# A change to a kernel

A Trainium2 kernel in raw Bass. Each change is traced through the code before it is run; then its result is given, and at the end why.

## The inputs

From the reference program:

~~~python
kernel_name = 'mk_macaron_d2_jaxref_r8_ed6a13'
~~~

The reference program's inputs, by name, type and shape:

~~~text
L0_attn_x: float32 [4, 256, 256]
L0_attn_Wq: float32 [2048, 256]
L0_attn_Wk: float32 [512, 256]
L0_attn_Wv: float32 [512, 256]
L0_attn_Wo: float32 [256, 2048]
L0_ffn_w_gate_up: float32 [2048, 256]
L0_ffn_w_down: float32 [256, 1024]
L1_attn_W_qkv: float32 [768, 256]
L1_attn_W_o: float32 [256, 256]
L1_ffn_gate_w: float32 [8, 256]
L1_ffn_w_gate: float32 [8, 256, 176]
L1_ffn_w_up: float32 [8, 256, 176]
L1_ffn_w_down: float32 [8, 176, 256]
L1_ffn_sw_gate: float32 [256, 704]
L1_ffn_sw_up: float32 [256, 704]
L1_ffn_sw_down: float32 [704, 256]
L1_ffn_shared_gate_w: float32 [256, 1]
~~~

## The kernel

This version passes the check below. Parts that the changes do not touch are left out, as marked.

~~~python
import math
from contextlib import ExitStack
import concourse.bass as bass
from concourse import mybir
P = 128
D = 256
KD = D // P
NB = 4
S = 256
TOK = NB * S
TT = TOK // P
HALF = TOK // 2
TPH = HALF // P
UPH = 2
INTER = 1024
JF = INTER // P
E, I_EXP, I_SH = 8, 176, 704
JM = -(-(E * I_EXP + I_SH) // P)
GATES = E + 1
GLU = 3 * D
H0, KV0 = 16, 4
GRP = H0 // KV0
SC0 = P ** -0.5
NS0 = 2 * H0
RU = KV0 + H0
# ... lines 26 to 30 left out
EPS = 1e-5
SX = 2.0 ** 6
SW = 2.0 ** 10
SH = 2.0 ** 5
SQ = 2.0 ** 4
SP = 2.0 ** 10
SR = 2.0 ** 8
A_N, B_N, C_N, D_N = GLU + D, 4 * D, GLU, D
F32, F16, BF16 = mybir.dt.float32, mybir.dt.float16, mybir.dt.bfloat16
ALU = mybir.AluOpType
ACT = mybir.ActivationFunctionType
AX = mybir.AxisListType
PASSES = ((0, 0), (0, 1), (1, 0))
def macaron(nc, x_in, wa_in, wb_in, wc_in, wd_in, wg_in, rope0_in, rope1_in, mask_in, idf_in,
# ... lines 45 to 47 left out
    with ctx:
        def sb(name, shape, dt):
            return ctx.enter_context(nc.sbuf_tensor(name, shape, dt))
        def sem(name):
            return ctx.enter_context(nc.semaphore(name))
        WA = sb("WA", [P, A_N * (JF + 1)], F32)
        WB = sb("WB", [P, B_N * (JF + 1)], F32)
        WC = sb("WC", [P, C_N * (JM + 1)], F32)
        WD = WB[:, 0:D_N * 9]
        WA16 = WA[:, 0:A_N * JF].bitcast(F16).rearrange("p (c s n) -> p c s n", c=JF, s=2)
# ... lines 58 to 60 left out
        WGR = sb("WGR", [P, KD, 16], F32)
        WGS = sb("WGS", [P, 2, KD, 16], F16)
        X = sb("X", [P, TT, D], F32)
        XT = sb("XT", [P, 2, KD, TOK], F16)
        XN = sb("XN", [P, 2, 2, D], F32)
        BST = sb("BST", [P, NB, 2, 6], F32)
        MV = sb("MV", [P, NB, 2, 2], F32)
        RSTD = sb("RSTD", [P, NB, 2, 2], F32)
        NHALF = sb("NHALF", [P, 2], F32)
# ... lines 70 to 73 left out
        KVR = sb("KVR", [P, NK0 + 2 * TT * KV0 * P], F16)
        KT0 = KVR[:, 0:NK0].rearrange("p (s g t) -> p s g t", s=2, g=KV0)
        V0 = KVR[:, NK0:].rearrange("p (s t n) -> p s t n", s=2, t=TT)
        KZ1 = KVR[:, 0:H1 * HALF].rearrange("p (h t) -> p h t", h=H1)
        QT1 = KVR[:, H1 * HALF:].rearrange("p (h t) -> p h t", t=HALF)
        ARENA = sb("ARENA", [P, 3584], F32)
# ... lines 80 to 83 left out
        HH = ARENA[:, 0:1024].bitcast(F16).rearrange("p (a s n) -> p a s n", a=2, s=2)
# ... lines 85 to 87 left out
        RC = ARENA[:, 2048:2560].rearrange("p (a t e f) -> p a t e f", a=2, t=TPH, e=E)
        RL = ARENA[:, 2560:2624].rearrange("p (t n) -> p t n", t=TPH)
        RE = ARENA[:, 2624:3136].rearrange("p (a t n) -> p a t n", a=8, t=TPH)
        CMB = sb("CMB", [P, TPH, P], F16)
        CBT = sb("CBT", [P, 2, HALF], F16)
        ST = sb("ST", [P, 2, 4, 2], F32)
# ... lines 94 to 99 left out
        MASK = sb("MASK", [P, P], BF16)
        IDH = sb("IDH", [P, P], F16)
        IDB = sb("IDB", [P, P], BF16)
        IDF = sb("IDF", [P, P], F32)
        ZERO = sb("ZERO", [P, P], F16)
        SWT = sb("SWT", [P, 1], F32)
        LNSP = sb("LNSP", [P, 1], F32)
        TRI = sb("TRI", [P, E, E], F32)
        SEL = sb("SEL", [P, JM * P], F16)
        PS = ctx.enter_context(nc.psum_tensor("PS", [P, 8, 512], F32))
        GATE, UP, COMB = (4, 7), 5, 6
        QB, OB = 4, 7
# ... lines 112 to 131 left out
        v_in, v_hi, v_lo = sem("v_in"), sem("v_hi"), sem("v_lo")
# ... lines 133 to 144 left out
        def after(eng, semaphore, count):
            if not isinstance(count, int) or count > 0:
                eng.wait_ge(semaphore, count)
        TILES = [JF, JF, JM, JM]
        STEPS = [0, 2 * JF, 4 * JF, 4 * JF + 2 * JM, 4 * JF + 4 * JM]
        GLU_TURN, GLU_OF = [0, 2, 3, 6], [0, 2, 3, 5]
        Y_SCALE = [0.5 / (SH * SW), 1.0 / (SQ * SW), 0.5 / (SH * SW), 0.5 / (SH * SW), 1.0 / (SQ * SW),
                   0.5 / (SH * SW)]
        TURNS = [(n, h) for n in range(5) for h in range(2)] + [(5, 0), (6, 0), (5, 1), (6, 1)]
        NORMS = [t for t in TURNS if t[0] != 5]
        ROUTED = [(3, 0), (3, 1), (6, 0), (6, 1)]
        def turn_count(n, u):
            return UPH * TURNS.index((n, u // UPH)) + u % UPH
        def norm_count(n, u):
            return UPH * NORMS.index((n, u // UPH)) + u % UPH
        def steps_before(f, hf):
            return STEPS[f] + hf * TILES[f]
        def y_ready(eng, phase, u):
            hf = u // UPH
            if phase in GLU_OF:
                f = GLU_OF.index(phase)
                eng.wait_ge(down_done, steps_before(f, hf) + TILES[f])
            elif phase == 1:
                eng.wait_ge(proj_done, NS0 * hf + NS0 - 1 + u % UPH)
            else:
                eng.wait_ge(proj1_done, u + 1)
        def weights(f):
            return WA16 if f < 2 else WC16
        def y_tiles(u):
            return PS[:, u, :].rearrange("p (t n) -> p t n", t=2)
        def split_a(j):
            return j, WA[:, ds((j + 1) * A_N, A_N)], WA16[:, j, 0, :], WA16[:, j, 1, :], 1
        def split_b(j):
            raw = WB[:, ds((j + 1) * B_N, B_N)].rearrange("p (h n) -> p h n", h=2)
            return JF + j, raw, WB16[:, ds(2 * j, 2), 0, :], WB16[:, ds(2 * j, 2), 1, :], 1
        def split_c(number, c):
            return number, WC[:, ds((c + 1) * C_N, C_N)], WC16[:, c, 0, :], WC16[:, c, 1, :], 1
        def split_d(j):
            return 3 * JF + 2 * j + 1, WD[:, ds((j + 1) * D_N, D_N)], WD16[:, j, 0, :], WD16[:, j, 1, :], 2
        W_ALL = 5 * JF + 1
        def share(x, i):
            if len(x.shape) == 3:
                return x[:, i, :]
            n = x.shape[1] // 2
            return x[:, i * n:(i + 1) * n]
        def wait_split(eng, count):
            eng.wait_ge(w_lo, count)
            eng.wait_ge(w_lo_pool, count)
        def splits(f, hf, j):
            if (f, hf) == (0, 0):
                return [] if isinstance(j, int) and j >= JF - 2 else [split_a(j + 2)]
            if (f, hf) == (0, 1):
                return [split_b(j)]
            if (f, hf) == (1, 0):
                return [split_c(2 * JF + j, j)]
            if (f, hf) == (1, 1):
                return [split_c(3 * JF + 2 * j, JF + j), split_d(j)]
            if (f, hf) == (2, 0) and isinstance(j, int) and j == 0:
                return [split_c(W_ALL - 1, JM - 1)]
            return []
        HOSTED = {(0, 0): (0, 1), (0, 1): (1, 0), (1, 0): (2, 1), (1, 1): (3, 0), (2, 0): (3, 1),
                  (2, 1): (4, 0), (3, 0): (6, 1), (3, 1): None}
        def run_glu(eng, f, hf, step, side):
            first = 5 if HOSTED[f, hf] in ROUTED else 3
            for j in range(first):
                step(f, hf, j, j % 2)
                side(f, hf, j)
            pairs = (TILES[f] - 1) // 2 - ((f, hf) == (0, 0))
            with eng.Fori((first - 1) // 2, pairs) as pair:
                for e in range(2):
                    step(f, hf, 2 * pair + 1 + e, 1 - e)
            for j in range(2 * pairs + 1, TILES[f]):
                step(f, hf, j, j % 2)
        def lagged(i, x, k, n):
            if isinstance(i, int) and not 0 <= 4 * i + x - k < 4 * n:
                return None
            return (i - 1 if x < k else i), (x - k) % 4
        P0, P1 = H0 // 2, H1 // 4
        N_CONST = 3
        ROUTE_STEPS = 14
        def half_of(q, hf):
            return slice(hf * HALF, (hf + 1) * HALF)
        def odd_bank(hf):
            return 2 * (1 - hf)
        @block.sync
        def _(sp):
            x3 = x_in.rearrange("b (t p) d -> p (b t) d", p=P)
            o3 = out.rearrange("b (t p) d -> p (b t) d", p=P)
            sp.dma_start(X[:, 0:TPH, :], x3[:, 0:TPH, :]).then_inc(dma_x[0], 16)
            sp.dma_start(WA[:, A_N:2 * A_N], wa_in[:, 0:A_N]).then_inc(dma_a[0], 16)
            sp.dma_start(WA[:, 2 * A_N:3 * A_N], wa_in[:, A_N:2 * A_N]).then_inc(dma_a[1], 16)
            sp.dma_start(X[:, TPH:, :], x3[:, TPH:, :]).then_inc(dma_x[1], 16)
            sp.dma_start(WA[:, 3 * A_N:4 * A_N], wa_in[:, 2 * A_N:3 * A_N]).then_inc(dma_a[2], 16)
            sp.dma_start(WA[:, 4 * A_N:5 * A_N], wa_in[:, 3 * A_N:4 * A_N]).then_inc(dma_a[3], 16)
            sp.dma_start(WA[:, 5 * A_N:], wa_in[:, 4 * A_N:]).then_inc(dma_a[4], 16)
            sp.dma_start(WB[:, B_N:], wb_in).then_inc(dma_b[0], 16)
            sp.dma_start(WC[:, C_N:9 * C_N], wc_in[:, 0:8 * C_N]).then_inc(dma_c[0], 16)
            sp.dma_start(WC[:, 9 * C_N:], wc_in[:, 8 * C_N:]).then_inc(dma_c[1], 16)
            sp.wait_ge(proj_done, 2 * NS0)
            sp.dma_start(WD[:, D_N:], wd_in).then_inc(dma_d, 16)
            for u in range(NB):
                sp.wait_ge(x_sum, 5 * NB + u + 1)
                sp.dma_start(o3[:, 2 * u:2 * u + 2, :], X[:, 2 * u:2 * u + 2, :]).then_inc(dma_out, 16)
            sp.wait_ge(dma_out, 16 * NB)
        @block.gpsimd
        def _(pool):
# ... lines 251 to 255 left out
            pl.memset(CMB[:, :, :], 0.0).then_inc(zeroed, 1)
            pl.memset(SWT[:, :], SW).then_inc(zeroed, 1)
            pool.wait_ge(zeroed, 6)
            pl.dma_start(SEL[0:32, :], sel_in).then_inc(dma_sel, 16)
            def turn(n, hf):
                for u in range(UPH * hf, UPH * hf + UPH):
                    c = norm_count(n, u)
                    pool.wait_ge(bn_done, 2 * c + 2)
                    pl.tensor_scalar(RSTD[:, u, 0, :], MV[:, u, :, 1], SX ** -2, EPS * SX ** -2,
                                     ALU.mult, ALU.add).then_inc(var_scaled, 1)
                    pool.wait_ge(var_scaled, c + 1)
                    pl.tensor_tensor(RSTD[:, u, 1, :], RSTD[:, u, 0, :], NHALF[:, :],
                                     ALU.pow).then_inc(rstd_done, 1)
            def split(c, raw, hi, lo, back):
                r = share(raw, 1)
                pool.wait_ge(w_hi, c + 1)
                pl.tensor_tensor(r, r, SWT[:, :].broadcast_to(list(r.shape)), ALU.mult).then_inc(w_scaled, 1)
                pool.wait_ge(w_scaled, c + 1)
                pl.tensor_tensor(share(lo, 1), r, share(hi, 1), ALU.subtract).then_inc(w_lo_pool, 1)
            def glu_step(f, hf, j, a):
                for x in splits(f, hf, j):
                    split(*x)
            def glu_side(f, hf, j):
                if j == 0:
                    turn(*HOSTED[f, hf])
            def rope_sine(r, a):
                pool.wait_ge(rope_swap, 2 * r + 2)
                t2 = T2[:, a, :].rearrange("p (b t) -> p b t", b=2)
                pl.tensor_tensor(t2, t2, ROPE0[:, 1:2, :].broadcast_to([P, 2, S]), ALU.mult).then_inc(rope_sin, 1)
            def rope_add(r, a):
                pool.wait_ge(rope_cos, r + 1)
                pool.wait_ge(rope_sin, r + 1)
                after(pool, rope_lo, r)
                pl.tensor_tensor(T3[:, :], T1[:, a, :], T2[:, a, :], ALU.add).then_inc(rope_sum, 1)
            def step0(hf, p, x):
                st, r = NS0 * hf + 4 * p + x, RU * hf + KV0 + 2 * p
                more, before = not (isinstance(p, int) and p == P0 - 1), not (isinstance(p, int) and p == 0)
                if x == 0 and before:
                    rope_add(r + 1, 1)
                if x == 2 and more:
                    rope_add(r + 2, 0)
                pool.wait_ge(recip_done, st + 1)
                pr = PR0[:, x % 2, :].rearrange("p (q k) -> p q k", q=2)
                rs = ST[:, x % 2, 3, :].rearrange("p (q k) -> p q k", k=1)
                pl.tensor_tensor(pr, pr, rs.broadcast_to([P, 2, S]), ALU.mult).then_inc(norm_done, 1)
                if x % 2 and more:
                    rope_sine(r + 2 + x // 2, x // 2)
            def attention0(hf, n, th):
                for i in range(KV0):
                    rope_sine(RU * hf + i, i % 2)
                    rope_add(RU * hf + i, i % 2)
                turn(n, th)
                for i in range(2):
                    rope_sine(RU * hf + KV0 + i, i % 2)
                    rope_add(RU * hf + KV0 + i, i % 2)
                for x in range(4):
                    step0(hf, 0, x)
                with pool.Fori(1, P0 - 1) as p:
                    for x in range(4):
                        step0(hf, p, x)
                for x in range(4):
                    step0(hf, P0 - 1, x)
            def attention1(hf, n, th):
                for i in range(TPH):
# ... lines 320 to 325 left out
                    pool.wait_ge(qk1_hi, 2 * t + 2)
                    q4 = QK1[:, a, 0:H1, :].rearrange("p h (c s n) -> p h c s n", c=2, s=2)
                    k4 = QK1[:, a, H1:, :].rearrange("p h (s c n) -> p h s c n", c=2, s=2)
                    pl.tensor_tensor(q4[:, :, :, 1, :], t4[:, 0:H1].broadcast_to([P, H1, 2, DH1]),
                                     q4[:, :, :, 0, :], ALU.subtract).then_inc(qk1_lo, 1)
                    pl.tensor_tensor(k4[:, :, 1, :, :], t4[:, H1:].broadcast_to([P, H1, 2, DH1]),
                                     k4[:, :, 0, :, :], ALU.subtract).then_inc(qk1_lo, 1)
                    if i == 1:
                        turn(n, th)
            split(*split_a(0))
            turn(0, 0)
            split(*split_a(1))
            run_glu(pool, 0, 0, glu_step, glu_side)
            run_glu(pool, 0, 1, glu_step, glu_side)
            pool.wait_ge(dma_const, 16 * N_CONST)
            attention0(0, 1, 1)
            attention0(1, 2, 0)
            run_glu(pool, 1, 0, glu_step, glu_side)
            run_glu(pool, 1, 1, glu_step, glu_side)
            run_glu(pool, 2, 0, glu_step, lambda f, hf, j: None)
# ... lines 346 to 363 left out
        def _(act):
# ... lines 365 to 370 left out
            def split(c, raw, hi, lo, back):
                after(act, w_lo, c - back + 1)
                after(act, w_lo_pool, c - back + 1)
                sc.activation(hi, raw, ACT.Copy, scale=SW).then_inc(w_hi, 1)
            def turn_high(n, hf):
                for u in range(UPH * hf, UPH * hf + UPH):
                    act.wait_ge(turned, turn_count(n, u) + 1)
                    sc.activation(XT[:, 0, :, u * S:(u + 1) * S],
                                  PS[:, u, :].rearrange("p (k t) -> p k t", k=KD), ACT.Copy).then_inc(turned_hi, 1)
            def routing(n, hf):
                m = ROUTED.index((n, hf))
                act.wait_ge(route, ROUTE_STEPS * m + 2)
                sc.activation(RE[:, 1, :, 0:E], RE[:, 0, :, 0:E], ACT.Exp).then_inc(route_act, 1)
                sc.activation(RE[:, 1, :, E:GATES], RL[:, :, E:GATES], ACT.Tanh, scale=0.5).then_inc(route_act, 1)
            def glu_step(f, hf, j, a):
                st = steps_before(f, hf) + j
# ... lines 387 to 389 left out
                after(act, gated, st)
                sc.activation(T1[:, 0, :], PS[:, GATE[a], :], ACT.Tanh, scale=0.5 / (SX * SW)).then_inc(tanh_done, 1)
                for x in splits(f, hf, j):
                    split(*x)
# ... lines 394 to 397 left out
                after(act, down_done, st if isinstance(j, int) and j == 0 else st - 1)
                sc.activation(HH[:, a, 0, :], T3[:, :], ACT.Copy).then_inc(hid_hi, 1)
            def glu_side(f, hf, j):
                t = HOSTED[f, hf]
                if t and j == 2:
                    turn_high(*t)
                if t in ROUTED and j == 3:
                    routing(*t)
            def rope_swapped(r, bank, a):
                act.wait_ge(rope_in, r + 1)
                after(act, rope_sum, r - 1)
                lo, hi = slice(0, P // 2), slice(P // 2, P)
                sc.activation(T2[lo, a, :], PS[hi, bank, :], ACT.Copy).then_inc(rope_swap, 1)
                sc.activation(T2[hi, a, :], PS[lo, bank, :], ACT.Copy).then_inc(rope_swap, 1)
            def rope_high(r, hi):
                act.wait_ge(rope_sum, r + 1)
                sc.activation(hi, T3[:, :], ACT.Copy).then_inc(rope_hi, 1)
            def step0(hf, p, x):
                st, r = NS0 * hf + 4 * p + x, RU * hf + KV0 + 2 * p
                more, before = not (isinstance(p, int) and p >= P0 - 1), not (isinstance(p, int) and p in (0, P0))
                if lagged(p, x, 2, P0):
                    act.wait_ge(pt_done, st - 1)
                    after(act, pv_done, st - 3)
                    bank = odd_bank(hf) + 1 if x % 2 else 6
                    sc.activation(PT0[:, x % 2, 0, :], PS[:, bank, :], ACT.Copy, scale=SP).then_inc(pt_hi, 1)
                if lagged(p, x, 0, P0):
                    act.wait_ge(shift_done, st + 1)
                    bank = odd_bank(hf) if x % 2 else 5
                    for qt in range(2):
                        sc.activation(PR0[:, x % 2, qt * S:(qt + 1) * S], PS[:, bank, qt * S:(qt + 1) * S],
                                      ACT.Exp, bias=ST[:, x % 2, 1, qt:qt + 1], scale=SC0 / SQ ** 2,
                                      accum_out=ST[:, x % 2, 2, qt:qt + 1]).then_inc(exp_done, 1)
                if lagged(p, x, 3, P0):
                    act.wait_ge(pv_done, st - 2)
                    sc.activation(OT0[:, 1 - x % 2, 0, :], PS[:, OB, 0:S], ACT.Copy, scale=1 / SP).then_inc(ot_hi, 1)
                if x % 2 and more:
                    rope_swapped(r + 2 + x // 2, QB, x // 2)
                if x == 0 and before:
                    act.wait_ge(scores, st)
                    rope_high(r + 1, QT0[:, 1, 0, :])
                if x == 2 and more:
                    act.wait_ge(scores, st)
                    rope_high(r + 2, QT0[:, 0, 0, :])
            def attention0(hf, n, th):
                r = RU * hf
                for i in range(KV0):
                    rope_swapped(r + i, QB + i % 2, i % 2)
                    if i:
                        rope_high(r + i - 1, KT0[:, 0, i - 1, :])
                    if hf:
                        step0(0, P0, i) if i < 3 else None
                rope_high(r + KV0 - 1, KT0[:, 0, KV0 - 1, :])
                for i in range(TPH):
                    t = TPH * hf + i
                    act.wait_ge(v_in, t + 1)
                    sc.activation(V0[:, 0, t, :], PS[:, 6 + i % 2, :], ACT.Copy, scale=SQ / (SX * SW)).then_inc(v_hi, 1)
                turn_high(n, th)
                for i in range(2):
                    rope_swapped(r + KV0 + i, QB + i, i)
                for i in range(2):
                    rope_high(r + KV0 + i, QT0[:, i, 0, :])
                for x in range(4):
                    step0(hf, 0, x)
                with act.Fori(1, P0 - 1) as p:
                    for x in range(4):
                        step0(hf, p, x)
                for x in range(4):
                    step0(hf, P0 - 1, x)
            def copies1(hf, i):
                t = TPH * hf + i
                act.wait_ge(qk1_turned, t + 1)
                q = PS[:, 6, :].bitcast(F16).rearrange("p (h t) -> p h t", t=P)
                k = PS[P // 2:, 7, :].bitcast(F16).rearrange("p (h t) -> p h t", t=P)
                after(act, pv1_done, NG1 * hf)
                sc.activation(QT1[:, :, i * P:(i + 1) * P], q, ACT.Copy).then_inc(q1_copied, 1)
                act.wait_ge(kz_zero, 2)
                act.wait_ge(k1_copied, t + 1)
                sc.activation(KZ1.rearrange("p (h e) t -> p h e t", e=2)[P // 2:, :, 1, i * P:(i + 1) * P], k,
                              ACT.Copy).then_inc(q1_copied, 1)
            def step1(hf, p, q):
                g = NG1 * hf + 4 * p + q
                if lagged(p, q, 2, P1):
                    act.wait_ge(pt1_done, g - 1)
                    after(act, pv1_done, g - 3)
                    sc.activation(PT1[:, q % 2, 0, :], PS[:, 6:8, :].rearrange("p a n -> p (a n)")[:, 0:768],
                                  ACT.Copy).then_inc(pt1_hi, 1)
                if lagged(p, q, 0, P1):
                    act.wait_ge(shifted1, g + 1)
                    bank = 4 if q % 2 else 2 * hf
                    sc.activation(PR1[:, q % 2, :].rearrange("p (b n) -> p b n", b=2),
                                  PS[:, bank:bank + 2, 0:384], ACT.Exp, bias=LNSP[:, :],
                                  scale=SC1 / SQ ** 2).then_inc(exp1_done, 1)
            def attention1(hf, n, th):
                for i in range(TPH):
                    t, a = TPH * hf + i, i % 2
                    act.wait_ge(v1_in, t + 1)
                    sc.activation(VB1[:, 0, t, :, 0:DH1], PS[:, 4 + a, 0:D].rearrange("p (h n) -> p h n", n=DH1),
                                  ACT.Copy, scale=SQ / (SX * SW)).then_inc(v1_hi, 1)
                    act.wait_ge(rope1_sum, t + 1)
                    if i >= 2:
# ... lines 498 to 501 left out
                    sc.activation(q4[:, :, :, 0, :], t4[:, 0:H1].broadcast_to([P, H1, 2, DH1]),
                                  ACT.Copy).then_inc(qk1_hi, 1)
                    sc.activation(k4[:, :, 0, :, :], t4[:, H1:].broadcast_to([P, H1, 2, DH1]),
                                  ACT.Copy).then_inc(qk1_hi, 1)
                    if i:
                        copies1(hf, i - 1)
# ... lines 508 to 522 left out
            act.wait_ge(dma_wg, 16)
            sc.activation(WGS[:, 0, :, :], WGR[:, :, :], ACT.Copy, scale=SW).then_inc(wg_hi, 1)
            act.wait_ge(dma_a[1], 16)
            split(*split_a(1))
# ... lines 527 to 546 left out
        def _(dve):
            v = nc.vector
            def split(c, raw, hi, lo, back):
                dve.wait_ge(w_hi, c + 1)
                v.scalar_tensor_tensor(share(lo, 0), share(raw, 0), SW, share(hi, 0), ALU.mult,
                                       ALU.subtract).then_inc(w_lo, 1)
            def add_phase(phase, u):
                y_ready(dve, phase, u)
                v.scalar_tensor_tensor(X[:, 2 * u:2 * u + 2, :], y_tiles(u), Y_SCALE[phase],
                                       X[:, 2 * u:2 * u + 2, :], ALU.mult, ALU.add).then_inc(x_sum, 1)
            def turn_stats(n, hf):
                phase = n - 1 if n < 5 else 4
                for u in range(UPH * hf, UPH * hf + UPH):
                    c = norm_count(n, u)
                    if n:
                        add_phase(phase, u)
                        dve.wait_ge(x_sum, phase * NB + u + 1)
                    else:
                        dve.wait_ge(dma_x[hf], 16)
                    for t in range(2):
                        v.bn_stats(BST[:, u, t, :], X[:, 2 * u + t, :]).then_inc(bn_half, 1)
                    dve.wait_ge(bn_half, 2 * c + 2)
                    for t in range(2):
                        v.bn_aggr(MV[:, u, t, :], BST[:, u, t, :]).then_inc(bn_done, 1)
            def turn_norm(n, hf):
                for u in range(UPH * hf, UPH * hf + UPH):
                    dve.wait_ge(rstd_done, norm_count(n, u) + 1)
                    for t in range(2):
                        v.tensor_scalar(XN[:, u % 2, t, :], X[:, 2 * u + t, :], MV[:, u, t, 0:1],
                                        RSTD[:, u, 1, t:t + 1], ALU.subtract, ALU.mult).then_inc(xn_done, 1)
            def turn_low(n, hf):
                for u in range(UPH * hf, UPH * hf + UPH):
                    dve.wait_ge(turned_hi, turn_count(n, u) + 1)
                    v.tensor_tensor(XT[:, 1, :, u * S:(u + 1) * S], PS[:, u, :].rearrange("p (k t) -> p k t", k=KD),
                                    XT[:, 0, :, u * S:(u + 1) * S], ALU.subtract).then_inc(turned_lo, 1)
            made = [0]
            def link(ins):
                made[0] += 1
                ins.then_inc(route, 1)
                dve.wait_ge(route, made[0])
            def per_expert(x):
                return x.broadcast_to([P, TPH, E])
# ... lines 589 to 618 left out
            def routing_turned(n, hf):
                dve.wait_ge(cmb_turned, ROUTED.index((n, hf)) + 1)
                v.tensor_copy(CBT[:, hf, :], PS[:, 2 * hf + 1, 0:HALF // 2].bitcast(F16)).then_inc(cbt_done, 1)
# ... lines 622 to 641 left out
            def glu_side(f, hf, j):
                t = HOSTED[f, hf]
                if t is None:
                    if j == 1:
                        add_phase(5, 0)
                        add_phase(5, 1)
                    return
                if j < 3:
                    (turn_stats, turn_norm, turn_low)[j](*t)
                if t in ROUTED and j >= 3:
                    (routing_ranks, routing_weights)[j - 3](*t)
            def glu(f, hf):
                run_glu(dve, f, hf, glu_step, glu_side)
                if HOSTED[f, hf] in ROUTED:
                    routing_turned(*HOSTED[f, hf])
            def rope_cosine(r, bank, a):
                dve.wait_ge(rope_swap, 2 * r + 2)
                after(dve, rope_sum, r - 1)
                v.tensor_tensor(T1[:, a, :].rearrange("p (b t) -> p b t", b=2),
                                PS[:, bank, :].rearrange("p (b t) -> p b t", b=2),
                                ROPE0[:, 0:1, :].broadcast_to([P, 2, S]), ALU.mult).then_inc(rope_cos, 1)
            def rope_low(r, lo, hi):
                dve.wait_ge(rope_hi, r + 1)
                v.tensor_tensor(lo, T3[:, :], hi, ALU.subtract).then_inc(rope_lo, 1)
            def step0(hf, p, x):
                st, r = NS0 * hf + 4 * p + x, RU * hf + KV0 + 2 * p
                more, before = not (isinstance(p, int) and p >= P0 - 1), not (isinstance(p, int) and p in (0, P0))
                if lagged(p, x, 0, P0):
                    dve.wait_ge(scores, st + 1)
                    bank = odd_bank(hf) if x % 2 else 5
                    v.tensor_reduce(ST[:, x % 2, 0, :], PS[:, bank, :].rearrange("p (q k) -> p q k", q=2),
                                    AX.X, ALU.max).then_inc(max_done, 1)
                    dve.wait_ge(max_done, st + 1)
                    v.tensor_scalar(ST[:, x % 2, 1, :], ST[:, x % 2, 0, :], -SC0 / SQ ** 2, None,
                                    ALU.mult).then_inc(shift_done, 1)
                if x == 0 and before:
                    rope_cosine(r + 1, QB, 1)
                if x == 2 and more:
                    rope_cosine(r + 2, QB, 0)
                if x == 1 and before:
                    rope_low(r + 1, QT0[:, 1, 1, :], QT0[:, 1, 0, :])
                if x == 3 and more:
                    rope_low(r + 2, QT0[:, 0, 1, :], QT0[:, 0, 0, :])
                if lagged(p, x, 2, P0):
                    dve.wait_ge(pt_hi, st - 1)
                    bank = odd_bank(hf) + 1 if x % 2 else 6
                    v.scalar_tensor_tensor(PT0[:, x % 2, 1, :], PS[:, bank, :], SP, PT0[:, x % 2, 0, :], ALU.mult,
                                           ALU.subtract).then_inc(pt_lo, 1)
                if lagged(p, x, 0, P0):
                    dve.wait_ge(exp_done, 2 * st + 2)
                    v.reciprocal(ST[:, x % 2, 3, :], ST[:, x % 2, 2, :]).then_inc(recip_done, 1)
                if lagged(p, x, 3, P0):
                    dve.wait_ge(ot_hi, st - 2)
                    v.scalar_tensor_tensor(OT0[:, 1 - x % 2, 1, :], PS[:, OB, 0:S], 1 / SP, OT0[:, 1 - x % 2, 0, :],
                                           ALU.mult, ALU.subtract).then_inc(ot_lo, 1)
            def attention0(hf, n, th):
                r = RU * hf
                for i in range(KV0):
                    rope_cosine(r + i, QB + i % 2, i % 2)
                    if i:
                        rope_low(r + i - 1, KT0[:, 1, i - 1, :], KT0[:, 0, i - 1, :])
                    if hf:
                        step0(0, P0, i) if i < 3 else None
                rope_low(r + KV0 - 1, KT0[:, 1, KV0 - 1, :], KT0[:, 0, KV0 - 1, :])
                for i in range(TPH):
                    t = TPH * hf + i
                    dve.wait_ge(v_hi, t + 1)
                    v.scalar_tensor_tensor(V0[:, 1, t, :], PS[:, 6 + i % 2, :], SQ / (SX * SW), V0[:, 0, t, :],
                                           ALU.mult, ALU.subtract).then_inc(v_lo, 1)
                    if i == 1:
                        turn_stats(n, th)
                turn_norm(n, th)
                turn_low(n, th)
                for i in range(2):
                    rope_cosine(r + KV0 + i, QB + i, i)
                for i in range(2):
                    rope_low(r + KV0 + i, QT0[:, i, 1, :], QT0[:, i, 0, :])
                for x in range(4):
                    step0(hf, 0, x)
                with dve.Fori(1, P0 - 1) as p:
                    for x in range(4):
                        step0(hf, p, x)
                for x in range(4):
                    step0(hf, P0 - 1, x)
            def copies1(hf, i):
                t = TPH * hf + i
                dve.wait_ge(qk1_turned, t + 1)
                dve.wait_ge(kz_zero, 2)
                after(dve, pv1_done, NG1 * hf)
                k = PS[0:P // 2, 7, :].bitcast(F16).rearrange("p (h t) -> p h t", t=P)
                v.tensor_copy(KZ1.rearrange("p (h e) t -> p h e t", e=2)[0:P // 2, :, 0, i * P:(i + 1) * P],
                              k).then_inc(k1_copied, 1)
            def step1(hf, p, q):
                g = NG1 * hf + 4 * p + q
                a = q % 2
                if lagged(p, q, 0, P1):
# ... lines 738 to 743 left out
                    v.tensor_scalar(MB1[:, a, :], ST[:, a, 0:2, :].rearrange("p q b -> p (q b)"), -1.0, None,
                                    ALU.mult).then_inc(shift1_done, 1)
                if lagged(p, q, 2, P1):
                    dve.wait_ge(pt1_hi, g - 1)
                    v.tensor_tensor(PT1[:, a, 1, :], PS[:, 6:8, :].rearrange("p a n -> p (a n)")[:, 0:768],
                                    PT1[:, a, 0, :], ALU.subtract).then_inc(pt1_lo, 1)
                if item := lagged(p, q, 3, P1):
                    a = 1 - a
# ... lines 752 to 755 left out
                    v.tensor_tensor(O1S[:, TPH * hf:TPH * hf + 4, ds((4 * item[0] + item[1]) * DH1, DH1)], o[:, :, 0:DH1],
                                    R1[:, a, :].rearrange("p (t n) -> p t n", n=1).broadcast_to([P, 4, DH1]),
                                    ALU.mult).then_inc(o1_done, 1)
            def attention1(hf, n, th):
                for i in range(TPH):
# ... lines 761 to 830 left out
        def _(pe):
            te = nc.tensor
            def product(dst, left, right, first=True, last=True):
                for n, (a, b) in enumerate(PASSES):
                    ins = te.matmul(dst, left(a), right(b), start=first and n == 0, stop=last and n == 2,
                                    skip_group_check=True)
                return ins
            def turn(n, hf):
                for u in range(UPH * hf, UPH * hf + UPH):
                    if n == 5:
                        pe.wait_ge(o1_done, NG1 * (hf + 1))
                    else:
                        pe.wait_ge(xn_done, 2 * norm_count(n, u) + 2)
                    for t in range(2):
                        for k in range(KD):
                            src = O1S[:, 2 * u + t, k * P:(k + 1) * P] if n == 5 else XN[:, u % 2, t, k * P:(k + 1) * P]
                            ins = te.transpose(PS[:, u, k * S + t * P:k * S + (t + 1) * P], src, IDF[:, :])
                    ins.then_inc(turned, 1)
            def clear(hf):
                for u in range(UPH * hf, UPH * hf + UPH):
                    te.matmul(PS[:, u, :], ZERO[:, :], SEL[:, 0:512], start=True, stop=False, skip_group_check=True)
            def route_logits(n, hf):
                pe.wait_ge(turned_lo, turn_count(n, UPH * hf + 1) + 1)
                if (n, hf) == (3, 0):
                    pe.wait_ge(wg_lo, 1)
                for t in range(TPH):
                    tok = slice((TPH * hf + t) * P, (TPH * hf + t + 1) * P)
                    for k in range(KD):
                        ins = product(PS[:, 2 * hf, t * 16:(t + 1) * 16], lambda s: XT[:, s, k, tok],
                                      lambda s: WGS[:, s, k, :], k == 0, k == KD - 1)
                ins.then_inc(logits, 1)
            def route_turn(n, hf):
                m = ROUTED.index((n, hf))
                pe.wait_ge(route, ROUTE_STEPS * (m + 1))
                for t in range(TPH):
                    ins = te.transpose(PS[:, 2 * hf + 1, :].bitcast(F16)[:, t * P:(t + 1) * P], CMB[:, t, :], IDH[:, :])
                ins.then_inc(cmb_turned, 1)
            def down(f, hf, j, a, st):
                pe.wait_ge(hid_lo, st + 1)
                w = weights(f)
                for t in range(TPH):
                    ins = product(y_tiles(UPH * hf + t // 2)[:, t % 2, :], lambda s: HH[:, a, s, t * P:(t + 1) * P],
                                  lambda s: w[:, j, s, 2 * D:3 * D], first=False, last=False)
                ins.then_inc(down_done, 1)
            def last_down(f, hf):
                j = TILES[f] - 1
                down(f, hf, j, j % 2, steps_before(f, hf) + j)
# ... lines 878 to 912 left out
                def side(f, hf, j):
                    t = HOSTED[f, hf]
                    if t and j == 2:
                        turn(*t)
                    if t in ROUTED and j == 3:
                        route_logits(*t)
# ... lines 919 to 921 left out
            def queries(hf, h, bank, r, read):
                pe.wait_ge(rope_cos, read)
                for k in range(KD):
                    ins = product(PS[:, bank, :], lambda s: WB16[:, h, s, k * P:(k + 1) * P],
                                  lambda s: XT[:, s, k, hf * HALF:(hf + 1) * HALF], k == 0, k == KD - 1)
                ins.then_inc(rope_in, 1)
            def step0(hf, p, x):
                st, r = NS0 * hf + 4 * p + x, RU * hf + KV0 + 2 * p
                a = x % 2
                if lagged(p, x, 0, P0):
                    g = p // (GRP // 2)
                    if x % 2 == 0:
                        pe.wait_ge(rope_lo, r + x // 2 + 1)
                    after(pe, exp_done, 2 * st - 2)
                    bank = odd_bank(hf) if a else 5
                    for qt in range(2):
                        q0 = a * S + qt * P
                        ins = product(PS[:, bank, qt * S:(qt + 1) * S], lambda s: QT0[:, x // 2, s, q0:q0 + P],
                                      lambda s: KT0[:, s, g, a * S:(a + 1) * S], True, qt == 1)
                        if qt == 0:
                            te.matmul(PS[:, bank, P:S], IDB[:, :], MASK[:, :], start=False, stop=True,
                                      skip_group_check=True)
                    ins.then_inc(scores, 1)
                if lagged(p, x, 2, P0):
                    pe.wait_ge(norm_done, st - 1)
                    after(pe, pt_lo, st - 3)
                    bank = odd_bank(hf) + 1 if a else 6
                    for qt in range(2):
                        for kt in range(2):
                            ins = te.transpose(PS[:, bank, kt * S + qt * P:kt * S + (qt + 1) * P],
                                               PR0[:, a, qt * S + kt * P:qt * S + (kt + 1) * P], IDF[:, :])
                    ins.then_inc(pt_done, 1)
                if item := lagged(p, x, 3, P0):
                    pp, xx = item
                    g = pp // (GRP // 2)
                    pe.wait_ge(pt_lo, st - 2)
                    after(pe, ot_lo, st - 3)
                    for kt in range(2):
                        ins = product(PS[:, OB, 0:S], lambda s: V0[:, s, TPH * hf + 2 * (xx % 2) + kt, ds(g * P, P)],
                                      lambda s: PT0[:, xx % 2, s, kt * S:(kt + 1) * S], kt == 0, kt == 1)
                    ins.then_inc(pv_done, 1)
                if item := lagged(p, x, 4, P0):
                    pp, xx = item
                    pe.wait_ge(ot_lo, st - 3)
                    for t in range(2):
                        ins = product(y_tiles(UPH * hf + xx % 2)[:, t, :], lambda s: OT0[:, xx % 2, s, t * P:(t + 1) * P],
                                      lambda s: WB16[:, 2 * pp + xx // 2, s, D:2 * D], False, False)
                    ins.then_inc(proj_done, 1)
                if x % 2 == 0 and not (isinstance(p, int) and p >= P0 - 1):
                    queries(hf, 2 * p + 2 + x // 2, QB, r + 2 + x // 2, r + 2 + x // 2)
            def attention0(hf, n, th):
                r = RU * hf
                tok = slice(hf * HALF, (hf + 1) * HALF)
                pe.wait_ge(turned_lo, turn_count(1, UPH * hf + 1) + 1)
                for i in range(KV0):
                    after(pe, rope_cos, r + i - 1)
                    for k in range(KD):
                        ins = product(PS[:, QB + i % 2, :], lambda s: WA16[:, i, s, GLU + k * P:GLU + (k + 1) * P],
                                      lambda s: XT[:, s, k, tok], k == 0, k == KD - 1)
                    ins.then_inc(rope_in, 1)
                    if hf:
                        step0(0, P0, i)
                    elif i == 0:
                        last_down(0, 1)
                for i in range(TPH):
                    t = TPH * hf + i
                    if i >= 2:
                        pe.wait_ge(v_lo, t - 1)
                    for k in range(KD):
                        ins = product(PS[:, 6 + i % 2, :].rearrange("p (c n) -> p c n", c=2),
                                      lambda s: XT[:, s, k, t * P:(t + 1) * P],
                                      lambda s: WA16[:, 4 + 2 * k:6 + 2 * k, s, GLU:], k == 0, k == KD - 1)
                    ins.then_inc(v_in, 1)
                if hf == 0:
                    wait_split(pe, 2 * JF)
                for i in range(2):
                    queries(hf, i, QB + i, r + KV0 + i, r + KV0)
                turn(n, th)
                clear(hf)
                pe.wait_ge(turned_lo, turn_count(n, UPH * th + 1) + 1)
                for x in range(4):
                    step0(hf, 0, x)
                with pe.Fori(1, P0 - 1) as p:
                    for x in range(4):
                        step0(hf, p, x)
                for x in range(4):
                    step0(hf, P0 - 1, x)
            def turn_qk(hf, i):
                t, a = TPH * hf + i, i % 2
                pe.wait_ge(qk1_lo, 2 * t + 2)
                after(pe, q1_copied, 2 * t)
                for x in range(H1):
                    src = QK1[:, a, :, :].rearrange("p h n -> p (h n)")[:, x * P:(x + 1) * P]
                    dst = PS[:, 6 if x < H1 // 2 else 7, :].bitcast(F16)
                    y = x % (H1 // 2)
                    ins = te.transpose(dst[:, y * P:(y + 1) * P], src, IDH[:, :])
                ins.then_inc(qk1_turned, 1)
# ... lines 1019 to 1108 left out
            def left_down(f, hf):
                return lambda: None, lambda: last_down(f, hf)
            def last_steps0():
                step0(1, P0, 1)
                step0(1, P0, 2)
                step0(1, P0, 3)
# ... lines 1115 to 1133 left out
    def feats(w):
        return np.stack([w[:P], w[P:]], axis=1)
    def glu(gate, up, down):
        n = -(-gate.shape[1] // P) * P
        g, u, d = np.zeros((D, n), np.float32), np.zeros((D, n), np.float32), np.zeros((n, D), np.float32)
        g[:, :gate.shape[1]], u[:, :gate.shape[1]], d[:gate.shape[1]] = gate, up, down
        return [np.concatenate([feats(g[:, c:c + P]).reshape(P, D), feats(u[:, c:c + P]).reshape(P, D),
                                d[c:c + P]], axis=1) for c in range(0, n, P)]
# ... lines 1142 to 1159 left out
    scale = f(SQ / (SX * SW))
    def angles(n, half):
        inv = f(1.0) / np.power(f(10000.0), (np.arange(0, 2 * half, 2, dtype=f) / f(2 * half)))
        return np.repeat(np.arange(n, dtype=f)[:, None] * inv[None, :], 2, axis=1)
# ... lines 1164 to 1179 left out
def kernel(**inputs):
# ... lines 1181 to 1187 left out
    for name, a in zip(names, [t["L0_attn_x"]] + _pack(np, t) + _tables(np)):
        a = np.ascontiguousarray(a)
        arrays[name + "_dram"] = a
        args.append(nc.dram_tensor(name + "_dram", a.shape, mybir.dt.from_np(a.dtype), kind="ExternalInput").ap())
    args.append(nc.dram_tensor("out_dram", (NB, S, D), F32, kind="ExternalOutput").ap())
# ... lines 1193 to 1195 left out
~~~

## The check

Each version is built for the chip and then run in the instruction-level simulator with its race detector on. The run must end, and the outputs must be finite and agree with the reference within bounds. A version can fail by a data race, a semaphore race, a deadlock, NaN or inf, wrong values, a read of memory that it has not written, or a refusal by the build. The simulator fills memory that was never written with NaN and refuses most reads of bytes that still belong to an earlier tile.

## Change 1, to the kernel above

~~~diff
--- before.py
+++ after.py
@@ -226,6 +226,8 @@
             return slice(hf * HALF, (hf + 1) * HALF)
         def odd_bank(hf):
             return 2 * (1 - hf)
+        def value_bank(hf, i):
+            return 2 * hf + i if i < 2 else 4 + i
         @block.sync
         def _(sp):
             x3 = x_in.rearrange("b (t p) d -> p (b t) d", p=P)
@@ -301,13 +303,13 @@
                 if x % 2 and more:
                     rope_sine(r + 2 + x // 2, x // 2)
             def attention0(hf, n, th):
-                for i in range(KV0):
+                for i in range(KV0 + 2):
                     rope_sine(RU * hf + i, i % 2)
-                    rope_add(RU * hf + i, i % 2)
-                turn(n, th)
-                for i in range(2):
-                    rope_sine(RU * hf + KV0 + i, i % 2)
-                    rope_add(RU * hf + KV0 + i, i % 2)
+                    if i:
+                        rope_add(RU * hf + i - 1, 1 - i % 2)
+                    if i == (3 if hf else 2):
+                        turn(n, th)
+                rope_add(RU * hf + KV0 + 1, 1)
                 for x in range(4):
                     step0(hf, 0, x)
                 with pool.Fori(1, P0 - 1) as p:
@@ -332,8 +334,8 @@
                                      k4[:, :, 0, :, :], ALU.subtract).then_inc(qk1_lo, 1)
                     if i == 1:
                         turn(n, th)
+            turn(0, 0)
             split(*split_a(0))
-            turn(0, 0)
             split(*split_a(1))
             run_glu(pool, 0, 0, glu_step, glu_side)
             run_glu(pool, 0, 1, glu_step, glu_side)
@@ -440,20 +442,31 @@
                     rope_high(r + 2, QT0[:, 0, 0, :])
             def attention0(hf, n, th):
                 r = RU * hf
+                def value_high(i):
+                    t = TPH * hf + i
+                    act.wait_ge(v_in, t + 1)
+                    sc.activation(V0[:, 0, t, :], PS[:, value_bank(hf, i), :], ACT.Copy,
+                                  scale=SQ / (SX * SW)).then_inc(v_hi, 1)
                 for i in range(KV0):
                     rope_swapped(r + i, QB + i % 2, i % 2)
                     if i:
                         rope_high(r + i - 1, KT0[:, 0, i - 1, :])
-                    if hf:
-                        step0(0, P0, i) if i < 3 else None
+                    if hf and i < 3:
+                        step0(0, P0, i)
+                    if not hf and i >= 2:
+                        value_high(i - 2)
+                if hf:
+                    value_high(0)
+                    value_high(1)
                 rope_high(r + KV0 - 1, KT0[:, 0, KV0 - 1, :])
-                for i in range(TPH):
-                    t = TPH * hf + i
-                    act.wait_ge(v_in, t + 1)
-                    sc.activation(V0[:, 0, t, :], PS[:, 6 + i % 2, :], ACT.Copy, scale=SQ / (SX * SW)).then_inc(v_hi, 1)
+                value_high(2)
+                rope_swapped(r + KV0, QB, 0)
+                value_high(3)
+                if hf:
+                    rope_swapped(r + KV0 + 1, QB + 1, 1)
                 turn_high(n, th)
-                for i in range(2):
-                    rope_swapped(r + KV0 + i, QB + i, i)
+                if not hf:
+                    rope_swapped(r + KV0 + 1, QB + 1, 1)
                 for i in range(2):
                     rope_high(r + KV0 + i, QT0[:, i, 0, :])
                 for x in range(4):
@@ -554,9 +567,9 @@
                 y_ready(dve, phase, u)
                 v.scalar_tensor_tensor(X[:, 2 * u:2 * u + 2, :], y_tiles(u), Y_SCALE[phase],
                                        X[:, 2 * u:2 * u + 2, :], ALU.mult, ALU.add).then_inc(x_sum, 1)
-            def turn_stats(n, hf):
+            def turn_stats(n, hf, units=range(UPH)):
                 phase = n - 1 if n < 5 else 4
-                for u in range(UPH * hf, UPH * hf + UPH):
+                for u in (UPH * hf + i for i in units):
                     c = norm_count(n, u)
                     if n:
                         add_phase(phase, u)
@@ -696,24 +709,33 @@
                                            ALU.mult, ALU.subtract).then_inc(ot_lo, 1)
             def attention0(hf, n, th):
                 r = RU * hf
+                def value_low(i):
+                    t = TPH * hf + i
+                    dve.wait_ge(v_hi, t + 1)
+                    v.scalar_tensor_tensor(V0[:, 1, t, :], PS[:, value_bank(hf, i), :], SQ / (SX * SW),
+                                           V0[:, 0, t, :], ALU.mult, ALU.subtract).then_inc(v_lo, 1)
                 for i in range(KV0):
                     rope_cosine(r + i, QB + i % 2, i % 2)
                     if i:
                         rope_low(r + i - 1, KT0[:, 1, i - 1, :], KT0[:, 0, i - 1, :])
-                    if hf:
-                        step0(0, P0, i) if i < 3 else None
+                    if hf and i < 3:
+                        step0(0, P0, i)
+                    if not hf:
+                        turn_stats(n, th, (i,)) if i < 2 else value_low(i - 2)
+                if hf:
+                    turn_stats(n, th)
+                    value_low(0)
+                    value_low(1)
+                turn_norm(n, th)
                 rope_low(r + KV0 - 1, KT0[:, 1, KV0 - 1, :], KT0[:, 0, KV0 - 1, :])
-                for i in range(TPH):
-                    t = TPH * hf + i
-                    dve.wait_ge(v_hi, t + 1)
-                    v.scalar_tensor_tensor(V0[:, 1, t, :], PS[:, 6 + i % 2, :], SQ / (SX * SW), V0[:, 0, t, :],
-                                           ALU.mult, ALU.subtract).then_inc(v_lo, 1)
-                    if i == 1:
-                        turn_stats(n, th)
-                turn_norm(n, th)
+                value_low(2)
+                rope_cosine(r + KV0, QB, 0)
+                value_low(3)
+                if hf:
+                    rope_cosine(r + KV0 + 1, QB + 1, 1)
                 turn_low(n, th)
-                for i in range(2):
-                    rope_cosine(r + KV0 + i, QB + i, i)
+                if not hf:
+                    rope_cosine(r + KV0 + 1, QB + 1, 1)
                 for i in range(2):
                     rope_low(r + KV0 + i, QT0[:, i, 1, :], QT0[:, i, 0, :])
                 for x in range(4):
@@ -972,6 +994,13 @@
             def attention0(hf, n, th):
                 r = RU * hf
                 tok = slice(hf * HALF, (hf + 1) * HALF)
+                def values(i):
+                    t = TPH * hf + i
+                    for k in range(KD):
+                        ins = product(PS[:, value_bank(hf, i), :].rearrange("p (c n) -> p c n", c=2),
+                                      lambda s: XT[:, s, k, t * P:(t + 1) * P],
+                                      lambda s: WA16[:, 4 + 2 * k:6 + 2 * k, s, GLU:], k == 0, k == KD - 1)
+                    ins.then_inc(v_in, 1)
                 pe.wait_ge(turned_lo, turn_count(1, UPH * hf + 1) + 1)
                 for i in range(KV0):
                     after(pe, rope_cos, r + i - 1)
@@ -983,20 +1012,19 @@
                         step0(0, P0, i)
                     elif i == 0:
                         last_down(0, 1)
-                for i in range(TPH):
-                    t = TPH * hf + i
-                    if i >= 2:
-                        pe.wait_ge(v_lo, t - 1)
-                    for k in range(KD):
-                        ins = product(PS[:, 6 + i % 2, :].rearrange("p (c n) -> p c n", c=2),
-                                      lambda s: XT[:, s, k, t * P:(t + 1) * P],
-                                      lambda s: WA16[:, 4 + 2 * k:6 + 2 * k, s, GLU:], k == 0, k == KD - 1)
-                    ins.then_inc(v_in, 1)
+                    else:
+                        values(i - 1)
+                for i in range(0 if hf else KV0 - 1, TPH):
+                    values(i)
                 if hf == 0:
                     wait_split(pe, 2 * JF)
-                for i in range(2):
-                    queries(hf, i, QB + i, r + KV0 + i, r + KV0)
+                queries(hf, 0, QB, r + KV0, r + KV0 - 1)
+                if hf:
+                    queries(hf, 1, QB + 1, r + KV0 + 1, r + KV0)
                 turn(n, th)
+                if not hf:
+                    queries(hf, 1, QB + 1, r + KV0 + 1, r + KV0)
+                pe.wait_ge(v_lo, TPH * (hf + 1))
                 clear(hf)
                 pe.wait_ge(turned_lo, turn_count(n, UPH * th + 1) + 1)
                 for x in range(4):
~~~

### Trace

1. Diff inventory.
- `value_bank(hf, i)`: new helper. hf 0 gives banks 0, 1, 6, 7; hf 1 gives 2, 3, 6, 7.
- Pool `attention0`: one loop of six trips. `rope_sine(i)` comes first, then `rope_add(i - 1)`, with `turn(n, th)` at i = 2 (hf 0) or 3 (hf 1), then `rope_add(KV0 + 1)`. Touches T1, T2, T3, rope_sin, rope_sum.
- Pool start: `turn(0, 0)` moves ahead of `split(*split_a(0))`.
- ACT `attention0`: `value_high` is spread out. `rope_high` of K head 3 stays before the first query's `rope_swapped`, and the second query's swap goes before or after `turn_high`.
- DVE `turn_stats`: gains `units`.
- DVE `attention0`: `value_low`, stats, norm and `rope_cosine` are reordered.
- PE `attention0`: `values(i)` is interleaved with the K products, the `v_lo` wait moves before `clear(hf)`, and the queries' `read` counts become r+3 and r+4.

2. Value banks, hf = 0. Banks 0 and 1 last held the transposes of turn (1, 0). PE opens with `pe.wait_ge(turned_lo, turn_count(1, UPH * hf + 1) + 1)`, so DVE has read both, and ACT's copy precedes it through turned_hi. `values(0)` and `values(1)` write there after that wait. `values(2)` goes to bank 6 and `values(3)` to bank 7, both after `last_down(0, 1)`, whose `hid_lo` wait covers the last GLU step that used gate bank 7. Later `clear(0)` rewrites banks 0 and 1 and is guarded by `pe.wait_ge(v_lo, TPH * (hf + 1))`, which is 4. Closed.

3. Value banks, hf = 1. Banks 2 and 3 were the odd score and transpose banks of half 0.
- Last score is st 31 in bank 2. `step0(0, P0, 1)` on PE has st = 33 and waits norm_done >= 32, which follows recip_done 32 and so exp of st 31. Bank 2 is free.
- Last transpose is st 31 in bank 3. `step0(0, P0, 2)` waits pt_lo >= 32. Bank 3 is free, and bank 6 as well.
- Bank 7 held the last pv. `step0(0, P0, 3)` waits ot_lo >= 32. Free.
All four values follow these on PE, whose matmuls run in program order. No conflict.

4. K and query banks. `queries(hf, 0, QB, r + KV0, r + KV0 - 1)` waits rope_cos >= r+3. Bank 4 last held K head 2, index r+2, and its cosine is the (r+3)rd increment; that cosine itself waited for both swaps. The second query waits r+4 for bank 5, which held K head 3. Both counts fit.

5. Early turn on DVE, hf = 0. `turn_stats(1, 1, (0,))` handles u = 2 and (1,) handles u = 3, so norm_count stays in order. `add_phase(0, 2)` waits down_done >= 16, the sixteenth being `last_down(0, 1)`, which PE issues in trip i = 0 after the K head 0 product. PE needs hid_lo 16 for it, given by DVE before attention. No cycle there.

6. Rope pipeline, hf = 0, r = 0. Does the Pool lag agree with ACT's order? First trips:
- i = 0: Pool `rope_sine(0)` waits rope_swap >= 2. ACT `rope_swapped(0)` gives 2.
- i = 1: ACT `rope_swapped(1)` has `after(act, rope_sum, 0)`, no wait; rope_swap 4. Pool sine(1), then `rope_add(0, 0)`; rope_sum 1. ACT `rope_high(0)` follows swap 1 and waits rope_sum >= 1: met.
- i = 2: ACT swap(2) waits rope_sum >= 1, gives rope_swap 6. Pool sine(2), add(1) after rope_lo >= 1, rope_sum 2; ACT high(1) met. Pool `turn(1, 1)` needs bn_done from DVE trips 0 and 1, already issued.
- i = 3: ACT swap(3) waits rope_sum >= 2, gives rope_swap 8. Pool sine(3), add(2); rope_sum 3. ACT high(2) waits rope_sum >= 3: met.
In all of these trips ACT issues swap(i) before high(i - 1), so the lag by one works.

7. Last K head, where the ACT order differs. After its loop (and `value_high(1)`), ACT issues `rope_high(r + KV0 - 1, KT0[:, 0, KV0 - 1, :])`. Its first line is `act.wait_ge(rope_sum, r + 1)` with r = 3, so rope_sum >= 4. rope_sum stands at 3. The fourth increment is Pool's `rope_add(3, 1)`, issued in trip i = 4 after `rope_sine(RU * hf + i, i % 2)` with i = 4. That sine starts with `pool.wait_ge(rope_swap, 2 * r + 2)`, r = 4, so rope_swap >= 10. rope_swap stands at 8. The ninth and tenth increments come only from ACT `rope_swapped(r + KV0, QB, 0)`, placed below `rope_high(3)` and `value_high(2)`.

8. Can anything break the ring? ACT waits for rope_sum 4, Pool waits for rope_swap 10, and each increment lies behind the other's wait on an in-order queue. rope_sum is incremented only in `rope_add`, rope_swap only in `rope_swapped`. In the old Pool loop `rope_add(3)` followed `rope_sine(3)` directly, needing only rope_swap 8; the diff removed that. DVE cannot help: its `rope_low(3)` waits rope_hi >= 4, from the blocked ACT. PE may issue query 0 after rope_cos >= 3, yet nobody swaps it. The ring closes regardless of timing.

9. Remaining places. Pool's `turn(0, 0)` before `split_a(0)` needs DVE bn_done. ACT's split 0 needs no Pool result, while its split 1 waits for w_lo_pool 1; the DVE start order is in left-out lines, so that corner stays open. In hf = 1 the same rope_high and rope_swapped order would block again. `value_low` and `value_high` read the bank PE wrote under v_in and v_hi waits, legal PSUM reads for ACT and DVE.

10. Weighing. The bank moves are ordered, and no race was found before attention of half 0. The circular wait between ACT `rope_high(3)` and Pool `rope_sine(4)` is certain on every schedule and is met on the first `attention0` call, before any output is stored. The forecast is a deadlock.

Verdict before the run: it deadlocks (chance of passing: 3 in 100).

### Result

The version deadlocked.

~~~text
DeadlockException: Deadlock detected!
simulate(): machine quiescent with 14 timeline(s) still parked — deadlock:
  Core 0: ACT waits for PL, PL waits for ACT.
  The program has branches, so an instruction said to be still to come may never run.
  Core 0: ACT is stuck at I-1010 (Activation, kernel.py:416): rope_sum (Sem154) is 3 and must be >= 4. PL I-270 (TensorTensor, kernel.py:291) would add 1, but comes 2 instructions after I-266, where PL is stuck; 16 more instructions would add to it.
  Core 0: PL is stuck at I-266 (TensorTensor, kernel.py:286): rope_swap (Sem151) is 8 and must be >= 10. ACT I-1015 (Activation, kernel.py:412) would add 1, but comes 3 instructions after I-1010, where ACT is stuck; 31 more instructions wou
~~~

## Trying a fix

Steps 7 and 8 found this fault: ACT's `rope_high(3)` lacks `rope_sum` 4 (it is 3), and PL's `rope_sine(4)` lacks `rope_swap` 10 (it is 8). The repair puts ACT's query swap ahead of that `rope_high`, in both halves, keeping Pool's lag.

~~~diff
--- before.py
+++ after.py
@@ -459,7 +459,7 @@
                     value_high(0)
                     value_high(1)
+                rope_swapped(r + KV0, QB, 0)
                 rope_high(r + KV0 - 1, KT0[:, 0, KV0 - 1, :])
                 value_high(2)
-                rope_swapped(r + KV0, QB, 0)
                 value_high(3)
                 if hf:
~~~

The moved swap needs `rope_sum` r+3 and `rope_in` r+5. PE reaches query 0 without a `v_lo` wait, so both arrive, and `rope_add(3)` can follow `rope_sine(4)`. T2 slot 0 is free after `rope_add(2)`. The second swap already precedes both query `rope_high` calls. The remaining risk is a race in half 1, where Pool's turn waits on late stats; its waits appear acyclic, so a pass is likely. Chance of passing: 89 in 100.

The patched version passed the check.

The run confirms that moving ACT's swap ahead of `rope_high` cures the fault in half 0, and half 1 runs to its end with the same order; the patched version was not run on a chip. The Pool lag and the bank moves stay. ACT's copy of K head 3 now sits behind the first query's swap and its `rope_in` wait, so its earlier place in the queue is given up. The feared race in half 1 did not appear.

## Why change 1 failed

Two in-order queues deadlock when the increment that each one waits for sits behind the other's blocked wait and nothing else supplies it. The old Pool loop was protected because it added head 3 right after that head's own sine, which needed only the swaps already issued. A lag of one step is safe only where ACT issues swap i before high i - 1, and ACT reversed that order at the K-to-query boundary. The Trainium skill's PSUM page calls the ScalarE and GpSimdE queues strict FIFO, so a chip would hang too (not run).

The trace in hindsight. Steps 7 and 8 decided it. Step 6 prepared this by showing why heads 0 to 2 work.

Step 9 left the early `turn(0, 0)` open because DVE's start order is in left-out lines. The patched version keeps that order and passes, so the check finds no fault in it. The same pass settles, for the simulator, the bank moves of steps 2 to 4. Step 9's remark that half 1 would block again follows from the code but was not run, since half 0 stopped first.

To carry over. When one engine's pipeline is given a one-step lag, compare its order of waits and increments with the partner queue's at each boundary between loops, not just in the steady trips: here the partner's queue held the copy of the last K head ahead of the first query's swap.
